# A change to a kernel

A Trainium2 kernel in raw Bass. Each change is traced through the code before it is run; then its result is given, and at the end why.

## The inputs

From the reference program:

~~~python
kernel_name = 'mk_dlrm_tower_d1_rec_r8_64daf3'
~~~

The reference program's inputs, by name, type and shape:

~~~text
r_dense_output: float32 [2048, 128]
ids: int32 [2048, 26]
tbl_0: float32 [12500, 128]
tbl_1: float32 [1250, 128]
tbl_2: float32 [125000, 128]
tbl_3: float32 [1000, 128]
tbl_4: float32 [12500, 128]
tbl_5: float32 [1000, 128]
tbl_6: float32 [1000, 128]
tbl_7: float32 [1000, 128]
tbl_8: float32 [1000, 128]
tbl_9: float32 [1250, 128]
tbl_10: float32 [1250, 128]
tbl_11: float32 [1000, 128]
tbl_12: float32 [12500, 128]
tbl_13: float32 [12500, 128]
tbl_14: float32 [1250, 128]
tbl_15: float32 [1000, 128]
tbl_16: float32 [12500, 128]
tbl_17: float32 [12500, 128]
tbl_18: float32 [1000, 128]
tbl_19: float32 [1250, 128]
tbl_20: float32 [1000, 128]
tbl_21: float32 [12500, 128]
tbl_22: float32 [1250, 128]
tbl_23: float32 [12500, 128]
tbl_24: float32 [1250, 128]
tbl_25: float32 [1250, 128]
W_top1: float32 [607, 512]
b_top1: float32 [512]
W_top2: float32 [512, 256]
b_top2: float32 [256]
W_top3: float32 [256, 1]
~~~

## The kernel

This version passes the check below.

~~~python
from contextlib import ExitStack
import concourse.bass as bass
import numpy as np
from concourse import mybir
P = 128
B, D = 2048, 128
TABLES = 26
SLOTS = TABLES + 1
TILES = B // P
BLOCK_TILES = 4
BLOCKS = TILES // BLOCK_TILES
BLOCK = BLOCK_TILES * P
PAIR = 2 * P
ONEHOT_TABLES = [3, 5, 6, 7, 8, 11]
GATHERED = [t for t in range(TABLES) if t not in ONEHOT_TABLES]
ONE, GATH = len(ONEHOT_TABLES), len(GATHERED)
SLOT_TABLES = GATHERED + ONEHOT_TABLES
VOCAB = 1000
CHUNKS = 8
CHUNK_ROWS = VOCAB // CHUNKS
HALF = CHUNKS // 2
HALVES = 2
ONEHOT_BUFFERS = 3
UNITS_OH = 2 * ONE
FILLS = UNITS_OH // 2
START_FILLS = ONE // 2 + 1
assert ONE == 6, "the order of the steps below counts on it"
BESIDE = [ONE - 2, ONE - 4]
TR_SLOTS = 1 + GATH
TR_GROUPS = [range(s, min(s + 4, TR_SLOTS)) for s in range(0, TR_SLOTS, 4)]
SHARE = 4
STRIDE = P // SHARE
SIDE = SLOTS - 1
ROWS = STRIDE * (SHARE - 1) + SIDE
QUADS = P // SHARE
GRAM_UNIT = 8
UNITS = QUADS // GRAM_UNIT
PAIRS = SLOTS * (SLOTS - 1) // 2
COLUMNS = -(-(PAIRS + 1) // 3) * 3
KP = COLUMNS // 3
H1, H2 = 512, 256
N1 = H1 // P
PARTS = {False: {1: (0, BLOCK_TILES)}, True: {0: (0, 2), 1: (2, 2)}}
PAIR_UNITS = 4
SPLIT_PRODUCTS = [(0, 0), (1, 0), (0, 1)]
BANKS = 3
def turns(last):
    single, double = [], []
    for h in range(2):
        v = h * ONE
        gathers = not (last and h == 1)
        single += [("slots", 2 * h, g) for g in range(len(TR_GROUPS))]
        single += [("onehot", v + x) for x in range(2) if gathers]
        single += [("slots", 2 * h + 1, g) for g in range(len(TR_GROUPS))]
        single += [("onehot", v + x) for x in range(2, ONE) if gathers]
        double += [("gram", t, u) for t in (2 * h, 2 * h + 1) for u in range(UNITS)]
        if h in PARTS[last]:
            first, tiles = PARTS[last][h]
            single += [("pairsT", first, k) for k in range(3)] + [("h2", first, m) for m in range(tiles // 2)]
            double += [("pairs", first, n) for n in range(PAIR_UNITS)] + [("h1", first, n) for n in range(2)]
    mailboxes = {f"bank{k}": single[k::BANKS] for k in range(BANKS)}
    return mailboxes | {f"banks{k}": double[k::2] for k in range(2)}
USES = {last: turns(last) for last in (False, True)}
MAILBOXES = list(USES[False])
MAILBOX_OF = {last: {use: m for m in MAILBOXES for use in USES[last][m]} for last in (False, True)}
START_USES = {m: len(range(int(m[-1]), ONE, BANKS)) if m.startswith("bank") and m[:5] != "banks" else 0
              for m in MAILBOXES}
def pair_base(g):
    return g * (g - 1) // 2
def unit_slots(n):
    slots = list(range(8 * n + 1, min(8 * n + 9, SLOTS)))
    half = len(slots) // 2
    return [(g, k if k < half else 4 + k - half) for k, g in enumerate(slots)]
def build(nc, dense, ids, ids_t, tables, w1, w2, b2, w3, y):
    f32, f32r, f16, i32 = mybir.dt.float32, mybir.dt.float32r, mybir.dt.float16, mybir.dt.int32
    ALU = mybir.AluOpType
    ACT = mybir.ActivationFunctionType
    dense_v = dense.rearrange("(p t) d -> p t d", t=TILES)
    ids_v = ids.rearrange("(p t) f -> p t f", t=TILES)
    ctx = ExitStack()
    with ctx:
        def sb(name, shape, dt=f32):
            return ctx.enter_context(nc.sbuf_tensor(name, shape, dt))
        def sem(name):
            return ctx.enter_context(nc.semaphore(name))
        emb = sb("emb", [P, BLOCK_TILES, TR_SLOTS, D])
        emb_t = sb("emb_t", [P, 2, P, STRIDE])
        staged = sb("staged", [P, 2, P, ONE])
        ids_sb = sb("ids_sb", [P, BLOCK_TILES, TABLES], i32)
        hi = sb("hi", [CHUNK_ROWS, ONE, CHUNKS, D], f32r)
        lo = sb("lo", [CHUNK_ROWS, ONE, CHUNKS, D], f32r)
        onehot = sb("onehot", [CHUNK_ROWS, ONEHOT_BUFFERS, HALF, PAIR], f32r)
        ids_f = sb("ids_f", [ONE, B], f16)
        pick = sb("pick", [ONE, ONE], f16)
        row_i = sb("row_i", [P, CHUNKS], i32)
        row_f = sb("row_f", [P, CHUNKS])
        ident = sb("ident", [P, P])
        gram = sb("gram", [P, BLOCK_TILES, QUADS, SIDE])
        pairs = sb("pairs", [P, SHARE, COLUMNS])
        top_in = sb("top_in", [P, 4, 2, BLOCK], f32r)
        w1_sb = [sb(f"w1_{part}", [P, 4, H1], f32r) for part in ("hi", "lo")]
        w2_sb = [sb(f"w2_{part}", [P, N1, H2], f32r) for part in ("hi", "lo")]
        w3_sb = sb("w3_sb", [P, H2])
        b2_sb = sb("b2_sb", [P, H2])
        h2 = sb("h2", [P, 2, H2])
        y_block = sb("y_block", [P, BLOCK_TILES])
        y_sb = sb("y_sb", [P, TILES])
        dense_in = [top_in[:, 0, a, :] for a in range(2)]
        pairs_in = [top_in[0:KP, 1:4, a, :] for a in range(2)]
        h1_in = [[top_in[:, k, a, :] for k in (1, 2, 0, 3)] for a in range(2)]
        emb_t_row = emb_t[:, :, :, :].rearrange("p a b c -> p (a b c)")
        raw = emb_t_row[0:CHUNK_ROWS, 0:ONE * CHUNKS * D].rearrange("p (k c d) -> p k c d", k=ONE, c=CHUNKS)
        ids_raw = emb_t_row[0:ONE, ONE * CHUNKS * D:ONE * CHUNKS * D + B].bitcast(i32)
        w2_raw = emb[:, 2, :, :].rearrange("p s d -> p (s d)")[:, 0:N1 * H2].rearrange("p (k n) -> p k n", k=N1)
        w1_raw = emb[:, 3, :, :].rearrange("p s d -> p (s d)")[:, 0:5 * H1].rearrange("p (k n) -> p k n", k=5)
        bank_ps = [ctx.enter_context(nc.psum_tensor(f"bank_ps{k}", [P, 4, P], f32)) for k in range(BANKS)]
        ids_ps = ctx.enter_context(nc.psum_tensor("ids_ps", [P, 2, PAIR], f32))
        gram_ps = [ctx.enter_context(nc.psum_tensor(f"gram_ps{k}", [P, GRAM_UNIT, P], f32)) for k in range(2)]
        ids_ready = [sem(f"ids_ready{i}") for i in range(BLOCK_TILES)]
        dense_ready = [sem(f"dense_ready{i}") for i in range(BLOCK_TILES)]
        gathered = [sem(f"gathered{i}") for i in range(BLOCK_TILES)]
        raw_ready = [sem(f"raw_ready{k}") for k in range(ONE)]
        ids_t_ready = sem("ids_t_ready")
        w1_ready = sem("w1_ready")
        w2_ready = sem("w2_ready")
        vectors_ready = sem("vectors_ready")
        hi_made = sem("hi_made")
        lo_made = sem("lo_made")
        ids_f_made = sem("ids_f_made")
        zeroed = sem("zeroed")
        consts_made = sem("consts_made")
        rows_made = sem("rows_made")
        pads_made = sem("pads_made")
        w1_summed = sem("w1_summed")
        w_hi_made = sem("w_hi_made")
        w_lo_made = sem("w_lo_made")
        dense_hi_made = sem("dense_hi_made")
        dense_lo_made = sem("dense_lo_made")
        pairs_hi_made = sem("pairs_hi_made")
        h1_hi_made = sem("h1_hi_made")
        ids_spread = sem("ids_spread")
        onehot_ready = sem("onehot_ready")
        onehot_used = sem("onehot_used")
        moved = sem("moved")
        h2_biased = sem("h2_biased")
        h2_folded = sem("h2_folded")
        y_ready = sem("y_ready")
        y_stored = sem("y_stored")
        gather_begun, spread_begun = sem("gather_begun"), sem("spread_begun")
        full = {m: sem(f"{m}_full") for m in MAILBOXES}
        taken = {m: sem(f"{m}_taken") for m in MAILBOXES}
        takers = {m: 2 if m.startswith("banks") else 1 for m in MAILBOXES}
        def wait_full(eng, at, use):
            b, last = at
            m = MAILBOX_OF[last][use]
            filled = [[x for x in USES[z][m] if x[0] != "onehot"] for z in (False, last)]
            eng.wait_ge(full[m], b * len(filled[0]) + (filled[1].index(use) + 1))
        def takes(at, use, more):
            b, last = at
            m = MAILBOX_OF[last][use]
            return b * (takers[m] * len(USES[False][m])) \
                + takers[m] * (START_USES[m] + USES[last][m].index(use) + more)
        def wait_empty(eng, at, use):
            eng.wait_ge(taken[MAILBOX_OF[at[1]][use]], takes(at, use, 1))
        def wait_taken(eng, at, use):
            eng.wait_ge(taken[MAILBOX_OF[at[1]][use]], takes(at, use, 2))
        def halves(at, v):
            return at[0] * (HALVES * UNITS_OH) + HALVES * (ONE + v)
        def bank(at, use):
            m = MAILBOX_OF[at[1]][use]
            return bank_ps[int(m[-1])], full[m], taken[m]
        def banks(at, use):
            m = MAILBOX_OF[at[1]][use]
            return gram_ps[int(m[-1])], full[m], taken[m]
        def row(ps):
            return ps.rearrange("n g c -> n (g c)")
        block = ctx.enter_context(nc.Block())
        def load_raw(eng, k):
            table = tables[ONEHOT_TABLES[k]].rearrange("(p c) d -> p c d", c=CHUNKS)
            for rows in (slice(0, 112), slice(112, CHUNK_ROWS)):
                eng.dma_start(raw[rows, k, :, :], table[rows, :, :]).then_inc(raw_ready[k], 16)
        @block.sync
        def _(sp):
            def load_tile(t, i):
                sp.dma_start(ids_sb[:, i:i + 1, :], ids_v[:, bass.ds(t, 1), :]).then_inc(ids_ready[i], 16)
                sp.dma_start(emb[:, i, 0:1, :], dense_v[:, bass.ds(t, 1), :]).then_inc(dense_ready[i], 16)
            load_tile(0, 0)
            for k in range(1, ONE, 2):
                load_raw(sp, k)
            load_tile(1, 1)
            sp.dma_start(w2_raw, w2.rearrange("(k p) n -> p k n", p=P)).then_inc(w2_ready, 16)
            sp.dma_start(w1_raw[:, 3, :], w1[0:D, :]).then_inc(w1_ready, 16)
            sp.dma_start(w1_raw[:, 4, :], w1[D + COLUMNS:D + COLUMNS + D, :]).then_inc(w1_ready, 16)
            sp.dma_start(w1_raw[0:KP, 0:3, :], w1[D:D + COLUMNS, :].rearrange("(k p) n -> p k n", p=KP))\
              .then_inc(w1_ready, 16)
            for i, parts in ((2, 1), (3, 3)):
                sp.wait_ge(w_hi_made, parts)
                sp.wait_ge(w_lo_made, parts)
                load_tile(i, i)
            with sp.Fori(1, BLOCKS) as b:
                for i in range(BLOCK_TILES):
                    wait_taken(sp, (b - 1, False), ("slots", i, len(TR_GROUPS) - 1))
                    load_tile(b * BLOCK_TILES + i, i)
            sp.wait_ge(y_ready, BLOCKS + 1)
            sp.dma_start(y.rearrange("(p t) o -> p (t o)", t=TILES), y_sb[:, :]).then_inc(y_stored, 16)
            sp.wait_ge(y_stored, 16)
        @block.gpsimd
        def _(pool):
            pool.memset(ident[:, :], 0.0).then_inc(zeroed, 1)
            pool.memset(pick[:, :], 0.0).then_inc(zeroed, 1)
            pool.iota(row_i[:, :], pattern=[[1, CHUNKS]], base=0, channel_multiplier=CHUNKS).then_inc(consts_made, 1)
            pool.wait_ge(zeroed, 2)
            pool.affine_select(out=ident[:, :], in_=ident[:, :], compare_op=ALU.not_equal, fill=1.0, base=0,
                               pattern=[[-1, P]], channel_multiplier=1).then_inc(consts_made, 1)
            pool.affine_select(out=pick[:, :], in_=pick[:, :], compare_op=ALU.not_equal, fill=1.0, base=0,
                               pattern=[[-1, ONE]], channel_multiplier=1).then_inc(consts_made, 1)
            with pool.Fori(0, BLOCKS) as b:
                for i in range(BLOCK_TILES):
                    pool.wait_ge(ids_ready[i], b * 16 + 16)
                    pool.sem_inc(gather_begun, 1)
                    for s, t in enumerate(GATHERED):
                        pool.indirect_dma_start(
                            emb[:, i, 1 + s, :], None, tables[t],
                            bass.IndirectOffsetOnAxis(ap=ids_sb[:, i, t:t + 1], axis=0),
                        ).then_inc(gathered[i], 16)
        @block.scalar
        def _(act):
            act.dma_start(ids_raw, ids_t).then_inc(ids_t_ready, 16)
            for k in range(0, ONE, 2):
                load_raw(act, k)
            act.dma_start(b2_sb[:, :], b2.rearrange("(a n) -> a n", a=1).to_broadcast([P, H2])).then_inc(vectors_ready, 16)
            act.dma_start(w3_sb[:, :], w3.rearrange("(a n) o -> a (n o)", a=1).to_broadcast([P, H2]))\
               .then_inc(vectors_ready, 16)
            for k in range(ONE):
                act.wait_ge(raw_ready[k], 32)
                act.activation(hi[:, k, :, :], raw[:, k, :, :], ACT.Copy).then_inc(hi_made, 1)
            def stage(ps, u, free):
                act.activation(staged[:, :, :, u], ps[:, 0:2, :], ACT.Copy).then_inc(free, 1)
            for u in range(ONE):
                act.wait_ge(onehot_used, HALVES * (u + 1))
                stage(bank_ps[u % BANKS], u, taken[f"bank{u % BANKS}"])
            act.wait_ge(w2_ready, 16)
            act.activation(w2_sb[0][:, :, :], w2_raw, ACT.Copy).then_inc(w_hi_made, 1)
            act.wait_ge(w1_ready, 3 * 16)
            act.activation(w1_sb[0][0:KP, 0:3, :], w1_raw[0:KP, 0:3, :], ACT.Copy).then_inc(w_hi_made, 1)
            act.wait_ge(w1_summed, 1)
            act.activation(w1_sb[0][:, 3, :], w1_raw[:, 3, :], ACT.Copy).then_inc(w_hi_made, 1)
            act.wait_ge(pads_made, 3)
            def run_block(at):
                def take_onehot(v):
                    ps, _, free = bank(at, ("onehot", v))
                    act.wait_ge(onehot_used, halves(at, v + 1))
                    stage(ps, v % ONE, free)
                def move_staged(i):
                    act.activation(emb_t[:, i % 2, :, TR_SLOTS:SLOTS], staged[:, i % 2, :, :], ACT.Copy)\
                       .then_inc(moved, 1)
                def take_slots(i):
                    for g, slots in enumerate(TR_GROUPS):
                        use = ("slots", i, g)
                        ps, _, free = bank(at, use)
                        wait_full(act, at, use)
                        if g == 0:
                            act.activation(dense_in[0][:, i * P:(i + 1) * P], ps[:, 0, :], ACT.Copy)\
                               .then_inc(dense_hi_made, 1)
                        n = len(slots)
                        act.activation(emb_t[:, i % 2, :, slots[0]:slots[0] + n],
                                       ps[:, 0:n, :].rearrange("d f p -> d p f"), ACT.Copy).then_inc(free, 1)
                def take_gram(i, u):
                    use = ("gram", i, u)
                    ps, _, free = banks(at, use)
                    wait_full(act, at, use)
                    for j in (0, 1):
                        last = act.activation(
                            gram[STRIDE * j:STRIDE * j + SIDE, i, u * GRAM_UNIT:(u + 1) * GRAM_UNIT, :],
                            ps[STRIDE * j:STRIDE * j + SIDE, :, j * SIDE:(j + 1) * SIDE], ACT.Copy)
                    last.then_inc(free, 1)
                def take_pairs(first, tiles):
                    lanes = tiles * QUADS
                    for n in range(PAIR_UNITS):
                        use = ("pairs", first, n)
                        ps, _, free = banks(at, use)
                        wait_full(act, at, use)
                        for g, place in (x for x in unit_slots(n) if x[1] < 4):
                            last = act.activation(
                                pairs[0:lanes, :, pair_base(g):pair_base(g + 1)],
                                ps[0:lanes, place, :].rearrange("q (j f) -> q j f", j=SHARE)[:, :, 0:g], ACT.Copy)
                        last.then_inc(free, 1)
                def split_first_in(first, tiles):
                    lanes = tiles * QUADS
                    for k in range(3):
                        use = ("pairsT", first, k)
                        ps, _, _ = bank(at, use)
                        wait_full(act, at, use)
                        act.activation(pairs_in[0][:, k, 0:tiles * P].rearrange("k (q j) -> k q j", j=SHARE),
                                       ps[0:KP, :, 0:lanes].rearrange("k j q -> k q j"), ACT.Copy)\
                           .then_inc(pairs_hi_made, 1)
                def first_relu(first, tiles):
                    for n in range(2):
                        use = ("h1", first, n)
                        ps, _, _ = banks(at, use)
                        wait_full(act, at, use)
                        for k in range(2):
                            act.activation(h1_in[0][2 * n + k][:, 0:tiles * P],
                                           row(ps[:, 4 * k:4 * k + 4, :])[:, 0:tiles * P], ACT.Relu)\
                               .then_inc(h1_hi_made, 1)
                for h in range(2):
                    i, v = 2 * h, h * ONE
                    more = not (at[1] and h == 1)
                    top = h in PARTS[at[1]]
                    take_slots(i)
                    wait_taken(act, at, ("slots", i, len(TR_GROUPS) - 1))
                    move_staged(i)
                    move_staged(i + 1)
                    if more:
                        act.wait_ge(moved, at[0] * BLOCK_TILES + (i + 2))
                        take_onehot(v)
                    take_gram(i, 0)
                    take_gram(i, 1)
                    if more:
                        take_onehot(v + 1)
                    take_gram(i, 2)
                    take_slots(i + 1)
                    take_gram(i, 3)
                    beside = BESIDE[h] if more else 0
                    for u in range(UNITS):
                        if u < beside:
                            take_onehot(v + 2 + u)
                        take_gram(i + 1, u)
                    if top and not at[1]:
                        take_onehot(v + ONE - 2)
                    if top:
                        take_pairs(*PARTS[at[1]][h])
                        if not at[1]:
                            take_onehot(v + ONE - 1)
                        split_first_in(*PARTS[at[1]][h])
                        first_relu(*PARTS[at[1]][h])
            with act.Fori(0, BLOCKS - 1) as b:
                run_block((b, False))
            run_block((BLOCKS - 1, True))
        @block.vector
        def _(dve):
            dve.wait_ge(ids_t_ready, 16)
            dve.tensor_copy(ids_f[:, :], ids_raw).then_inc(ids_f_made, 1)
            dve.wait_ge(ids_f_made, 1)
            dve.memset(gram[:, :, :, :], 0.0).then_inc(pads_made, 1)
            dve.wait_ge(consts_made, 3)
            dve.tensor_copy(row_f[:, :], row_i[:, :]).then_inc(rows_made, 1)
            dve.wait_ge(rows_made, 1)
            def make_onehot(k, s, n):
                dve.tensor_tensor(
                    onehot[:, n % ONEHOT_BUFFERS, :, :],
                    ids_ps[0:CHUNK_ROWS, k, :].unsqueeze(1).to_broadcast([CHUNK_ROWS, HALF, PAIR]),
                    row_f[0:CHUNK_ROWS, s * HALF:(s + 1) * HALF].unsqueeze(2)
                    .to_broadcast([CHUNK_ROWS, HALF, PAIR]),
                    ALU.is_equal).then_inc(onehot_ready, 1)
            for u in range(ONE):
                dve.wait_ge(hi_made, u + 1)
                dve.tensor_tensor(lo[:, u, :, :], raw[:, u, :, :], hi[:, u, :, :].bitcast(f32), ALU.subtract)\
                   .then_inc(lo_made, 1)
                dve.wait_ge(ids_spread, u // 2 + 1)
                for s in range(HALVES):
                    n = HALVES * u + s
                    if n >= ONEHOT_BUFFERS:
                        dve.wait_ge(onehot_used, n + 1 - ONEHOT_BUFFERS)
                    make_onehot(u % 2, s, n)
            dve.wait_ge(lo_made, ONE)
            dve.memset(emb_t[:, :, :, SLOTS:STRIDE], 0.0).then_inc(pads_made, 1)
            dve.memset(pairs[:, :, PAIRS:PAIRS + 1], 1.0)
            dve.memset(pairs[:, :, PAIRS + 1:COLUMNS], 0.0).then_inc(pads_made, 1)
            def next_onehot(at, v, s):
                if v >= (ONE if at[1] else UNITS_OH + 2):
                    return
                if v % 2 == 0 and s == 0:
                    dve.wait_ge(ids_spread, at[0] * FILLS + (START_FILLS + v // 2))
                dve.wait_ge(onehot_used, halves(at, v) + (s + 1 - ONEHOT_BUFFERS))
                make_onehot(v % 2, s, HALVES * (ONE + v) + s)
            next_onehot((0, False), 0, 0)
            next_onehot((0, False), 0, 1)
            next_onehot((0, False), 1, 0)
            dve.wait_ge(w_hi_made, 1)
            dve.tensor_tensor(w2_sb[1][:, :, :], w2_raw, w2_sb[0][:, :, :].bitcast(f32), ALU.subtract)\
               .then_inc(w_lo_made, 1)
            dve.wait_ge(w1_ready, 3 * 16)
            dve.tensor_tensor(w1_raw[:, 3, :], w1_raw[:, 3, :], w1_raw[:, 4, :], ALU.add).then_inc(w1_summed, 1)
            dve.wait_ge(w_hi_made, 2)
            dve.tensor_tensor(w1_sb[1][0:KP, 0:3, :], w1_raw[0:KP, 0:3, :], w1_sb[0][0:KP, 0:3, :].bitcast(f32),
                              ALU.subtract).then_inc(w_lo_made, 1)
            dve.wait_ge(w_hi_made, 3)
            dve.wait_ge(w1_summed, 1)
            dve.tensor_tensor(w1_sb[1][:, 3, :], w1_raw[:, 3, :], w1_sb[0][:, 3, :].bitcast(f32), ALU.subtract)\
               .then_inc(w_lo_made, 1)
            dve.wait_ge(vectors_ready, 2 * 16)
            def run_block(at):
                def take_gram(i, u):
                    use = ("gram", i, u)
                    ps, _, free = banks(at, use)
                    wait_full(dve, at, use)
                    for j in (2, 3):
                        last = dve.tensor_copy(
                            gram[STRIDE * j:STRIDE * j + SIDE, i, u * GRAM_UNIT:(u + 1) * GRAM_UNIT, :],
                            ps[STRIDE * j:STRIDE * j + SIDE, :, j * SIDE:(j + 1) * SIDE])
                    last.then_inc(free, 1)
                def split_dense(i):
                    dve.wait_ge(dense_hi_made, at[0] * BLOCK_TILES + (i + 1))
                    wait_taken(dve, at, ("slots", i, 0))
                    dve.tensor_tensor(dense_in[1][:, i * P:(i + 1) * P], emb_t[:, i % 2, :, 0],
                                      dense_in[0][:, i * P:(i + 1) * P].bitcast(f32), ALU.subtract)\
                       .then_inc(dense_lo_made, 1)
                def take_pairs(first, tiles):
                    lanes = tiles * QUADS
                    for n in range(PAIR_UNITS):
                        use = ("pairs", first, n)
                        ps, _, free = banks(at, use)
                        wait_full(dve, at, use)
                        for g, place in (x for x in unit_slots(n) if x[1] >= 4):
                            last = dve.tensor_copy(
                                pairs[0:lanes, :, pair_base(g):pair_base(g + 1)],
                                ps[0:lanes, place, :].rearrange("q (j f) -> q j f", j=SHARE)[:, :, 0:g])
                        last.then_inc(free, 1)
                def split_first_in(first, tiles):
                    lanes = tiles * QUADS
                    for k in range(3):
                        ps, _, free = bank(at, ("pairsT", first, k))
                        dve.wait_ge(pairs_hi_made, at[0] * 3 + (3 * (first // 2 if at[1] else 0) + k + 1))
                        hi_part, lo_part = (pairs_in[a][:, k, 0:tiles * P].rearrange("k (q j) -> k q j", j=SHARE)
                                            for a in range(2))
                        dve.tensor_tensor(lo_part, ps[0:KP, :, 0:lanes].rearrange("k j q -> k q j"),
                                          hi_part.bitcast(f32), ALU.subtract).then_inc(free, 1)
                def first_relu(first, tiles):
                    for n in range(2):
                        ps, _, free = banks(at, ("h1", first, n))
                        for k in range(2):
                            dve.wait_ge(h1_hi_made, at[0] * 4 + (4 * (first // 2 if at[1] else 0) + 2 * n + k + 1))
                            last = dve.scalar_tensor_tensor(
                                h1_in[1][2 * n + k][:, 0:tiles * P], row(ps[:, 4 * k:4 * k + 4, :])[:, 0:tiles * P],
                                0.0, h1_in[0][2 * n + k][:, 0:tiles * P].bitcast(f32), ALU.max, ALU.subtract)
                        last.then_inc(free, 2)
                def last_layers(first, tiles):
                    for m in range(tiles // 2):
                        use = ("h2", first, m)
                        ps, _, free = bank(at, use)
                        wait_full(dve, at, use)
                        dve.wait_ge(h2_folded, at[0] * BLOCK_TILES + (first + 2 * m + 1))
                        dve.tensor_tensor(h2[:, :, :], ps[:, :, :].rearrange("p (t a) c -> p t (a c)", t=2),
                                          b2_sb[:, :].unsqueeze(1).to_broadcast([P, 2, H2]), ALU.add).then_inc(free, 1)
                        wait_taken(dve, at, use)
                        for k in range(2):
                            tile = first + 2 * m + k
                            dve.scalar_tensor_tensor(h2[:, k, :], h2[:, k, :], 0.0, w3_sb[:, :], ALU.max, ALU.mult,
                                                     accum_out=y_block[:, tile:tile + 1]).then_inc(h2_folded, 1)
                    dve.wait_ge(h2_folded, at[0] * BLOCK_TILES + (first + tiles + 1))
                    dve.tensor_copy(y_sb[:, bass.ds(at[0] * BLOCK_TILES + first, tiles)],
                                    y_block[:, first:first + tiles]).then_inc(y_ready, 1)
                for h in range(2):
                    i, v = 2 * h, h * ONE
                    more = not (at[1] and h == 1)
                    top = h in PARTS[at[1]]
                    def make(*which):
                        for x, s in which:
                            if more:
                                next_onehot(at, v + x, s)
                    split_dense(i)
                    make((1, 1))
                    take_gram(i, 0)
                    make((2, 0))
                    take_gram(i, 1)
                    make((2, 1), (3, 0))
                    take_gram(i, 2)
                    split_dense(i + 1)
                    take_gram(i, 3)
                    make((3, 1))
                    take_gram(i + 1, 0)
                    make((4, 0), (4, 1))
                    if h == 0:
                        make((5, 0))
                        take_gram(i + 1, 1)
                        make((5, 1))
                        take_gram(i + 1, 2)
                        make((6, 0), (6, 1))
                        take_gram(i + 1, 3)
                        make((7, 0))
                    else:
                        take_gram(i + 1, 1)
                        make((5, 0))
                        take_gram(i + 1, 2)
                        take_gram(i + 1, 3)
                        make((5, 1))
                    if top:
                        part = PARTS[at[1]][h]
                        ordinary = not at[1]
                        take_pairs(*part)
                        if ordinary:
                            make((6, 0))
                        split_first_in(*part)
                        if ordinary:
                            make((6, 1), (7, 0))
                        first_relu(*part)
                        last_layers(*part)
            dve.sem_inc(h2_folded, 1)
            with dve.Fori(0, BLOCKS - 1) as b:
                run_block((b, False))
            run_block((BLOCKS - 1, True))
        @block.tensor
        def _(pe):
            for m in MAILBOXES:
                pe.sem_inc(taken[m], takers[m])
            pe.wait_ge(consts_made, 3)
            pe.wait_ge(ids_f_made, 1)
            def spread(k, table, pair):
                return pe.matmul(ids_ps[:, k, :], pick[:, table:table + 1].to_broadcast([ONE, P]), ids_f[:, bass.ds(pair * PAIR, PAIR)],
                                 start=True, stop=True)
            def multiply(ps, u, n):
                for s in range(HALVES):
                    for c in range(HALF):
                        for part in (hi, lo):
                            chunk = s * HALF + c
                            last = pe.matmul(row(ps[:, 0:2, :]), part[:, u, chunk, :],
                                             onehot[:, (n + s) % ONEHOT_BUFFERS, c, :],
                                             start=chunk == 0 and part is hi, stop=chunk == CHUNKS - 1 and part is lo)
                    last.then_inc(onehot_used, 1)
                    if s == 0:
                        yield
            for u in range(ONE):
                if u == 0:
                    spread(0, 0, 0)
                    spread(1, 1, 0).then_inc(ids_spread, 1)
                elif u % 2 and u + 1 < ONE:
                    pe.wait_ge(onehot_ready, HALVES * (u + 1))
                    for k in range(2):
                        if u + 1 + k < ONE:
                            last = spread(k, u + 1 + k, 0)
                    last.then_inc(ids_spread, 1)
                pe.wait_ge(lo_made, u + 1)
                pe.wait_ge(taken[f"bank{u % BANKS}"], u // BANKS + 1)
                pe.wait_ge(onehot_ready, HALVES * u + 1)
                for _ in multiply(bank_ps[u % BANKS], u, HALVES * u):
                    pe.wait_ge(onehot_ready, HALVES * u + 2)
            pe.wait_ge(onehot_ready, HALVES * ONE)
            spread(0, 0, 1)
            spread(1, 1, 1).then_inc(ids_spread, 1)
            pe.wait_ge(pads_made, 3)
            def run_block(at):
                b, is_last = at
                def next_ids(v):
                    pe.wait_ge(onehot_ready, halves(at, v))
                    pe.sem_inc(spread_begun, 1)
                    for k in range(2):
                        if not is_last or v + k < ONE:
                            last = spread(k, (v + k) % ONE, b * 2 + (1 + (v + k) // ONE))
                    last.then_inc(ids_spread, 1)
                def onehot_gather(v):
                    use = ("onehot", v)
                    wait_empty(pe, at, use)
                    pe.wait_ge(onehot_ready, halves(at, v) + 1)
                    for _ in multiply(bank(at, use)[0], v % ONE, HALVES * (ONE + v)):
                        pe.wait_ge(onehot_ready, halves(at, v) + 2)
                def transpose_tile(i):
                    pe.wait_ge(gathered[i], b * (16 * GATH) + 16 * GATH)
                    pe.wait_ge(dense_ready[i], b * 16 + 16)
                    for g, slots in enumerate(TR_GROUPS):
                        use = ("slots", i, g)
                        ps, ready, _ = bank(at, use)
                        wait_empty(pe, at, use)
                        for s in slots:
                            last = pe.transpose(ps[:, s - slots[0], :], emb[:, i, s, :], ident[:, :])
                        last.then_inc(ready, 1)
                def gram_products(i, u):
                    use = ("gram", i, u)
                    ps, ready, _ = banks(at, use)
                    if u == 0:
                        for g in range(len(TR_GROUPS))[-BANKS:]:
                            wait_taken(pe, at, ("slots", i, g))
                        pe.wait_ge(moved, b * BLOCK_TILES + i + 1)
                    wait_empty(pe, at, use)
                    for k in range(GRAM_UNIT):
                        first = (u * GRAM_UNIT + k) * SHARE
                        quad = emb_t[:, i % 2, first:first + SHARE, :]
                        last = pe.matmul(ps[0:ROWS, k, 0:SHARE * SIDE], quad.rearrange("d j f -> d (j f)")[:, 0:ROWS],
                                         quad[:, :, 1:SLOTS], start=True, stop=True)
                    last.then_inc(ready, 1)
                def turn_products(first, tiles):
                    for u in (UNITS - 2, UNITS - 1):
                        wait_taken(pe, at, ("gram", first + tiles - 1, u))
                    for n in range(PAIR_UNITS):
                        use = ("pairs", first, n)
                        ps, ready, _ = banks(at, use)
                        wait_empty(pe, at, use)
                        for g, place in unit_slots(n):
                            last = pe.transpose(
                                ps[0:tiles * QUADS, place, :],
                                gram[:, first:first + tiles, :, g - 1].rearrange("f t q -> f (t q)"), ident[:, :])
                        last.then_inc(ready, 1)
                def turn_pairs(first, tiles):
                    lanes = tiles * QUADS
                    for n in (PAIR_UNITS - 2, PAIR_UNITS - 1):
                        wait_taken(pe, at, ("pairs", first, n))
                    for k in range(3):
                        use = ("pairsT", first, k)
                        ps, ready, _ = bank(at, use)
                        wait_empty(pe, at, use)
                        for j in range(SHARE):
                            last = pe.transpose(ps[0:KP, j, 0:lanes], pairs[0:lanes, j, k * KP:(k + 1) * KP],
                                                ident[0:lanes, 0:lanes])
                        last.then_inc(ready, 1)
                def first_layer(first, tiles):
                    cols = tiles * P
                    out = [row(banks(at, ("h1", first, n // 2))[0][:, 4 * (n % 2):4 * (n % 2) + 4, :])[:, 0:cols]
                           for n in range(N1)]
                    pe.wait_ge(w_lo_made, 3)
                    pe.wait_ge(dense_lo_made, b * BLOCK_TILES + (first + tiles))
                    for n in range(N1):
                        for w, x in SPLIT_PRODUCTS:
                            pe.matmul(out[n], w1_sb[w][:, 3, n * P:(n + 1) * P], dense_in[x][:, first * P:first * P + cols],
                                      start=(w, x) == (0, 0), stop=False)
                    for k in range(3):
                        wait_taken(pe, at, ("pairsT", first, k))
                        for n in range(N1):
                            for w, x in SPLIT_PRODUCTS:
                                last = pe.matmul(out[n], w1_sb[w][0:KP, k, n * P:(n + 1) * P],
                                                 pairs_in[x][:, k, 0:cols],
                                                 start=False, stop=k == 2 and (w, x) == SPLIT_PRODUCTS[-1])
                            if k == 2 and n % 2:
                                last.then_inc(banks(at, ("h1", first, n // 2))[1], 1)
                def second_layer(first, tiles):
                    for m in range(tiles // 2):
                        wait_empty(pe, at, ("h2", first, m))
                    for t in range(2):
                        for half in range(2):
                            if t == 0:
                                wait_taken(pe, at, ("h1", first, half))
                            for m in range(tiles // 2):
                                ps, ready, _ = bank(at, ("h2", first, m))
                                s = (2 * m + t) * P
                                for k in (2 * half, 2 * half + 1):
                                    for w, x in SPLIT_PRODUCTS:
                                        last = pe.matmul(row(ps[:, 2 * t:2 * t + 2, :]), h1_in[x][k][:, s:s + P],
                                                         w2_sb[w][:, k, :], start=k == 0 and (w, x) == (0, 0),
                                                         stop=k == N1 - 1 and (w, x) == SPLIT_PRODUCTS[-1])
                                if t == 1 and half == 1:
                                    last.then_inc(ready, 1)
                for h in range(2):
                    i, v = 2 * h, h * ONE
                    more = not (is_last and h == 1)
                    top = h in PARTS[is_last]
                    transpose_tile(i)
                    if more:
                        onehot_gather(v)
                    gram_products(i, 0)
                    if more:
                        next_ids(v + 2)
                    gram_products(i, 1)
                    if more:
                        onehot_gather(v + 1)
                    gram_products(i, 2)
                    transpose_tile(i + 1)
                    gram_products(i, 3)
                    beside = BESIDE[h] if more else 0
                    for u in range(UNITS):
                        if u == 1 and more:
                            next_ids(v + 4)
                        if u == 3 and h == 0 and not is_last:
                            next_ids(v + 6)
                        if u < beside:
                            onehot_gather(v + 2 + u)
                        gram_products(i + 1, u)
                    if top and not is_last:
                        onehot_gather(v + ONE - 2)
                    if top:
                        turn_products(*PARTS[is_last][h])
                        if not is_last:
                            next_ids(UNITS_OH)
                            onehot_gather(v + ONE - 1)
                        turn_pairs(*PARTS[is_last][h])
                        first_layer(*PARTS[is_last][h])
                        second_layer(*PARTS[is_last][h])
            with pe.Fori(0, BLOCKS - 1) as b:
                run_block((b, False))
            run_block((BLOCKS - 1, True))
def kernel(**inputs):
    import concourse.bacc as bacc
    from concourse.bass_utils import run_bass_kernel_spmd
    nc = bacc.Bacc("TRN2", target_bir_lowering=False, num_devices=1)
    arrays = {}
    def give(name, a):
        a = np.ascontiguousarray(a)
        arrays[name] = a
        return nc.dram_tensor(name, a.shape, mybir.dt.from_np(a.dtype), kind="ExternalInput").ap()
    ids = np.asarray(inputs["ids"])
    w1 = np.asarray(inputs["W_top1"])
    slot_feature = [0] + [1 + t for t in SLOT_TABLES]
    order = []
    for g in range(1, SLOTS):
        for f in range(g):
            i, j = sorted((slot_feature[f], slot_feature[g]))
            order.append(D + i * SLOTS - i * (i + 1) // 2 + j - i - 1)
    w1 = np.concatenate([w1[:D], w1[order], np.asarray(inputs["b_top1"])[None],
                         np.zeros((COLUMNS - PAIRS - 1, H1), w1.dtype), w1[D + PAIRS:]])
    ids_t = ids[:, ONEHOT_TABLES].reshape(P, TILES, ONE).transpose(2, 1, 0).reshape(ONE, B)
    args = [give("dense", inputs["r_dense_output"]), give("ids", ids), give("ids_t", ids_t)]
    args.append([give(f"table{t}", inputs[f"tbl_{t}"]) for t in range(TABLES)])
    args += [give("w1", w1), give("w2", inputs["W_top2"]),
             give("b2", inputs["b_top2"]), give("w3", inputs["W_top3"])]
    y = nc.dram_tensor("y", (B, 1), mybir.dt.float32, kind="ExternalOutput").ap()
    build(nc, *args, y)
    r = run_bass_kernel_spmd(nc, [arrays], core_ids=[0])
    return r.results[0]["y"]
~~~

## The check

Each version is built for the chip and then run in the instruction-level simulator with its race detector on. The run must end, and the outputs must be finite and agree with the reference within bounds. A version can fail by a data race, a semaphore race, a deadlock, NaN or inf, wrong values, a read of memory that it has not written, or a refusal by the build. The simulator fills memory that was never written with NaN and refuses most reads of bytes that still belong to an earlier tile.

## Change 1, to the kernel above

~~~diff
--- before.py
+++ after.py
@@ -29,9 +29,9 @@
 TR_SLOTS = 1 + GATH
 TR_GROUPS = [range(s, min(s + 4, TR_SLOTS)) for s in range(0, TR_SLOTS, 4)]
 SHARE = 4
-STRIDE = P // SHARE
 SIDE = SLOTS - 1
-ROWS = STRIDE * (SHARE - 1) + SIDE
+ROWS = SLOTS * SHARE - 1
+COPIES = [(j, SLOTS * j // 32 * 32, SLOTS * j + SIDE) for j in reversed(range(SHARE))]
 QUADS = P // SHARE
 GRAM_UNIT = 8
 UNITS = QUADS // GRAM_UNIT
@@ -84,7 +84,7 @@
         def sem(name):
             return ctx.enter_context(nc.semaphore(name))
         emb = sb("emb", [P, BLOCK_TILES, TR_SLOTS, D])
-        emb_t = sb("emb_t", [P, 2, P, STRIDE])
+        emb_t = sb("emb_t", [P, 2, P, SLOTS])
         staged = sb("staged", [P, 2, P, ONE])
         ids_sb = sb("ids_sb", [P, BLOCK_TILES, TABLES], i32)
         hi = sb("hi", [CHUNK_ROWS, ONE, CHUNKS, D], f32r)
@@ -95,7 +95,7 @@
         row_i = sb("row_i", [P, CHUNKS], i32)
         row_f = sb("row_f", [P, CHUNKS])
         ident = sb("ident", [P, P])
-        gram = sb("gram", [P, BLOCK_TILES, QUADS, SIDE])
+        gram = sb("gram", [ROWS, BLOCK_TILES, QUADS, SIDE])
         pairs = sb("pairs", [P, SHARE, COLUMNS])
         top_in = sb("top_in", [P, 4, 2, BLOCK], f32r)
         w1_sb = [sb(f"w1_{part}", [P, 4, H1], f32r) for part in ("hi", "lo")]
@@ -110,7 +110,7 @@
         h1_in = [[top_in[:, k, a, :] for k in (1, 2, 0, 3)] for a in range(2)]
         emb_t_row = emb_t[:, :, :, :].rearrange("p a b c -> p (a b c)")
         raw = emb_t_row[0:CHUNK_ROWS, 0:ONE * CHUNKS * D].rearrange("p (k c d) -> p k c d", k=ONE, c=CHUNKS)
-        ids_raw = emb_t_row[0:ONE, ONE * CHUNKS * D:ONE * CHUNKS * D + B].bitcast(i32)
+        ids_raw = gram[0:ONE, :, :, :].bitcast(i32).rearrange("p t q g -> p (t q g)")[:, 0:B]
         w2_raw = emb[:, 2, :, :].rearrange("p s d -> p (s d)")[:, 0:N1 * H2].rearrange("p (k n) -> p k n", k=N1)
         w1_raw = emb[:, 3, :, :].rearrange("p s d -> p (s d)")[:, 0:5 * H1].rearrange("p (k n) -> p k n", k=5)
         bank_ps = [ctx.enter_context(nc.psum_tensor(f"bank_ps{k}", [P, 4, P], f32)) for k in range(BANKS)]
@@ -130,7 +130,7 @@
         zeroed = sem("zeroed")
         consts_made = sem("consts_made")
         rows_made = sem("rows_made")
-        pads_made = sem("pads_made")
+        columns_made = sem("columns_made")
         w1_summed = sem("w1_summed")
         w_hi_made = sem("w_hi_made")
         w_lo_made = sem("w_lo_made")
@@ -245,7 +245,7 @@
             act.activation(w1_sb[0][0:KP, 0:3, :], w1_raw[0:KP, 0:3, :], ACT.Copy).then_inc(w_hi_made, 1)
             act.wait_ge(w1_summed, 1)
             act.activation(w1_sb[0][:, 3, :], w1_raw[:, 3, :], ACT.Copy).then_inc(w_hi_made, 1)
-            act.wait_ge(pads_made, 3)
+            act.wait_ge(columns_made, 1)
             def run_block(at):
                 def take_onehot(v):
                     ps, _, free = bank(at, ("onehot", v))
@@ -269,10 +269,9 @@
                     use = ("gram", i, u)
                     ps, _, free = banks(at, use)
                     wait_full(act, at, use)
-                    for j in (0, 1):
-                        last = act.activation(
-                            gram[STRIDE * j:STRIDE * j + SIDE, i, u * GRAM_UNIT:(u + 1) * GRAM_UNIT, :],
-                            ps[STRIDE * j:STRIDE * j + SIDE, :, j * SIDE:(j + 1) * SIDE], ACT.Copy)
+                    for j, start, end in COPIES:
+                        last = act.activation(gram[start:end, i, u * GRAM_UNIT:u * GRAM_UNIT + GRAM_UNIT // 2, :],
+                                              ps[start:end, 0:GRAM_UNIT // 2, j * SIDE:(j + 1) * SIDE], ACT.Copy)
                     last.then_inc(free, 1)
                 def take_pairs(first, tiles):
                     lanes = tiles * QUADS
@@ -283,7 +282,7 @@
                         for g, place in (x for x in unit_slots(n) if x[1] < 4):
                             last = act.activation(
                                 pairs[0:lanes, :, pair_base(g):pair_base(g + 1)],
-                                ps[0:lanes, place, :].rearrange("q (j f) -> q j f", j=SHARE)[:, :, 0:g], ACT.Copy)
+                                ps[0:lanes, place, 0:SHARE * SLOTS].rearrange("q (j f) -> q j f", j=SHARE)[:, :, 0:g], ACT.Copy)
                         last.then_inc(free, 1)
                 def split_first_in(first, tiles):
                     lanes = tiles * QUADS
@@ -342,7 +341,6 @@
             dve.wait_ge(ids_t_ready, 16)
             dve.tensor_copy(ids_f[:, :], ids_raw).then_inc(ids_f_made, 1)
             dve.wait_ge(ids_f_made, 1)
-            dve.memset(gram[:, :, :, :], 0.0).then_inc(pads_made, 1)
             dve.wait_ge(consts_made, 3)
             dve.tensor_copy(row_f[:, :], row_i[:, :]).then_inc(rows_made, 1)
             dve.wait_ge(rows_made, 1)
@@ -364,9 +362,8 @@
                         dve.wait_ge(onehot_used, n + 1 - ONEHOT_BUFFERS)
                     make_onehot(u % 2, s, n)
             dve.wait_ge(lo_made, ONE)
-            dve.memset(emb_t[:, :, :, SLOTS:STRIDE], 0.0).then_inc(pads_made, 1)
             dve.memset(pairs[:, :, PAIRS:PAIRS + 1], 1.0)
-            dve.memset(pairs[:, :, PAIRS + 1:COLUMNS], 0.0).then_inc(pads_made, 1)
+            dve.memset(pairs[:, :, PAIRS + 1:COLUMNS], 0.0).then_inc(columns_made, 1)
             def next_onehot(at, v, s):
                 if v >= (ONE if at[1] else UNITS_OH + 2):
                     return
@@ -395,10 +392,9 @@
                     use = ("gram", i, u)
                     ps, _, free = banks(at, use)
                     wait_full(dve, at, use)
-                    for j in (2, 3):
-                        last = dve.tensor_copy(
-                            gram[STRIDE * j:STRIDE * j + SIDE, i, u * GRAM_UNIT:(u + 1) * GRAM_UNIT, :],
-                            ps[STRIDE * j:STRIDE * j + SIDE, :, j * SIDE:(j + 1) * SIDE])
+                    for j, start, end in COPIES:
+                        last = dve.tensor_copy(gram[start:end, i, u * GRAM_UNIT + GRAM_UNIT // 2:(u + 1) * GRAM_UNIT, :],
+                                               ps[start:end, GRAM_UNIT // 2:GRAM_UNIT, j * SIDE:(j + 1) * SIDE])
                     last.then_inc(free, 1)
                 def split_dense(i):
                     dve.wait_ge(dense_hi_made, at[0] * BLOCK_TILES + (i + 1))
@@ -415,7 +411,7 @@
                         for g, place in (x for x in unit_slots(n) if x[1] >= 4):
                             last = dve.tensor_copy(
                                 pairs[0:lanes, :, pair_base(g):pair_base(g + 1)],
-                                ps[0:lanes, place, :].rearrange("q (j f) -> q j f", j=SHARE)[:, :, 0:g])
+                                ps[0:lanes, place, 0:SHARE * SLOTS].rearrange("q (j f) -> q j f", j=SHARE)[:, :, 0:g])
                         last.then_inc(free, 1)
                 def split_first_in(first, tiles):
                     lanes = tiles * QUADS
@@ -538,7 +534,7 @@
             pe.wait_ge(onehot_ready, HALVES * ONE)
             spread(0, 0, 1)
             spread(1, 1, 1).then_inc(ids_spread, 1)
-            pe.wait_ge(pads_made, 3)
+            pe.wait_ge(columns_made, 1)
             def run_block(at):
                 b, is_last = at
                 def next_ids(v):
@@ -587,8 +583,9 @@
                         wait_empty(pe, at, use)
                         for g, place in unit_slots(n):
                             last = pe.transpose(
-                                ps[0:tiles * QUADS, place, :],
-                                gram[:, first:first + tiles, :, g - 1].rearrange("f t q -> f (t q)"), ident[:, :])
+                                ps[0:tiles * QUADS, place, 0:ROWS],
+                                gram[:, first:first + tiles, :, g - 1].rearrange("f t q -> f (t q)"),
+                                ident[0:ROWS, 0:ROWS])
                         last.then_inc(ready, 1)
                 def turn_pairs(first, tiles):
                     lanes = tiles * QUADS
~~~

### Trace

1. The hunks in order.
- Constants: `STRIDE` goes, `ROWS = SLOTS * SHARE - 1` = 107, and `COPIES` is new.
- `emb_t` becomes [128, 2, 128, 27] and `gram` becomes [107, 4, 32, 26].
- `ids_raw` moves from the tail of `emb_t` to `gram` rows 0..5.
- `pads_made` (3 increments) becomes `columns_made` (1 increment).
- ScalarE `take_gram` now copies four partition ranges for k = 0..3 of a unit. VectorE copies the same ranges for k = 4..7. Previously each engine took two j values for all eight k.
- Both `take_pairs` read columns `0:108` as (4, 27).
- The memsets of `gram` and of the `emb_t` padding go.
- The `turn_products` transpose takes 107 partitions and writes columns `0:ROWS`, with `ident[0:ROWS, 0:ROWS]`.

2. Does `raw` still fit? A row of `emb_t` is 2·128·27 = 6912 floats. `raw` takes 6·8·128 = 6144. The old `ids_raw` would have ended at 8192, which no longer fits, hence the move. A row of `gram` is 4·32·26 = 3328, and `ids_raw` takes 2048. The DMA writes [6, 2048] int32 into a bitcast of the same width. SBUF use shrinks, so space is not a concern.

3. Can `gram` be overwritten before `ids_raw` is read? The only reader is `dve.tensor_copy(ids_f[:, :], ids_raw).then_inc(ids_f_made, 1)`. PE runs `pe.wait_ge(ids_f_made, 1)` before any matmul. Both writers of `gram` wait for a `gram` mailbox that PE fills later. The DMA write precedes the read through `ids_t_ready` 16. This closes.

4. Removed waits. The `pads_made` increments also told ScalarE and PE that the VectorE reads of `raw` were over. `columns_made` is incremented after `dve.wait_ge(lo_made, ONE)`, by the second `pairs` memset. ScalarE waits for it before `run_block`, so `emb_t` writes follow the `lo` reads, and its own `hi` reads precede `lo_made`. The two `pairs` memsets are adjacent on VectorE: column 351, then 352..353. The first has no semaphore. Its reader is PE, much later, and the old code had the same pair before a later wait. PE reads `pairs` only after VectorE has taken all `pairs` units, and those takes follow on the same queue.

5. Gram matmul. The stationary operand is `quad` viewed as (j f), columns 0..106. Row 27j+f is sample j, slot f. The moving operand is `quad[:, :, 1:SLOTS]`, 4·26 = 104 columns. With slots packed, (j f) is contiguous. Every one of the 27 slots is written, slots 0..20 by `take_slots` and 21..26 by `move_staged`. No padding remains to hold NaN. One product writes [107, 104] at a 128-column place, and four places fill a 2 KiB bank.

6. `COPIES` by hand, in the order the loop takes them:
- j=3: rows 64..106, column block 3.
- j=2: rows 32..79, block 2.
- j=1: rows 0..52, block 1.
- j=0: rows 0..25, block 0.
If the writes land in this order, rows 0..25 hold j=0, rows 26..52 j=1, rows 53..79 j=2 and rows 80..106 j=3. The needed rows are 27j to 27j+25: 0..25, 27..52, 54..79, 81..106. All are right. Rows 26, 53 and 80 are finite surplus. Row 106 exists, so all 107 rows are written and the removed memset is not missed.

7. Transpose back. `gram[:, ..., g - 1]` has 107 partitions and `ident[0:107, 0:107]` matches. The output has columns 0..106. `take_pairs` slices `0:108` and views it as j, f, then takes `[:, :, 0:g]` with g at most 26. The highest column read is 81+25 = 106. Column 107 is cut off by `0:g`. Pair values match the old layout, so the `w1` order stays right.

8. PSUM banks in `take_gram`. `gram_ps` is [128, 8, 128] float32, which is 4 KiB or two banks. ScalarE now reads places 0..3 (bank one) and VectorE places 4..7 (bank two). They work in different banks. The free count is still one increment per engine on a mailbox with two takers.

9. Shared `gram` bytes between engines: ScalarE writes quads u·8..u·8+3, VectorE u·8+4..u·8+7. They are disjoint.

10. Start partitions are 0, 32 and 64, with counts 26, 53, 48 and 43. The range from 32 with 48 partitions crosses a quadrant boundary at 64. The Trainium skill does not say whether such a range is limited, so a refusal by the build remains an open possibility.

11. The overlap of step 6, as a hazard. Rows 64..79 are written by j=3 and then by j=2, 32..52 by j=2 then j=1, and 0..25 by j=1 then j=0. They are the same free bytes each time. Inside `for j, start, end in COPIES` there is no wait, and only `last.then_inc(free, 1)` follows. What orders the writes? The queue starts the instructions in order. The skill's VectorE page says the drain between operations is a start-to-start gap and not a data-visibility fence.

12. Does the passing code lean on queue order for an adjacent overwrite? `dve.wait_ge(lo_made, ONE)` stands before the memset of `emb_t` padding whose bytes VectorE itself has just read as `raw`. `dve.wait_ge(h2_folded, ...)` stands before VectorE rewrites `h2`, which it wrote itself. `act.wait_ge(moved, ...)` stands before ScalarE rewrites `staged`, which it read itself. Each guards a same-engine overwrite. The old `take_gram` wrote disjoint rows, so it needed none.

13. Do the new writes get an indirect order? Between j=3 and j=2 of one unit no semaphore travels at all. On both engines, in every unit from the first, the two overlapping writes are adjacent and unguarded. Across units and blocks the order goes through PE as before.

14. Weighing. Mailbox counts are unchanged, so a deadlock is unlikely. Values are right if writes land in order. The build could object to the range from partition 32, but nothing printed establishes that. The fault most supported by the lines is the write-after-write on `gram`, which the race detector would meet at the first `take_gram`. The forecast is a data race. A pass remains possible if the detector counts in-order writes of one engine as ordered.

Verdict before the run: it fails with a data race (chance of passing: 36 in 100).

### Result

The version was refused by the build.

~~~text
AssertionError: Activation input 0 (gram_ps0) accesses 48 partitions starting at partition 32; an SBUF/PSUM operand of a non-DMA instruction must start at partition 0 (up to 128 partitions), 64 (up to 64) or 32 or 96 (up to 32)
  line 226, in build: @block.scalar
  line 337, in _: run_block((b, False))
  line 316, in run_block: take_gram(i, 0)
  line 273, in take_gram: last = act.activation(gram[start:end, i, u * GRAM_UNIT:u * GRAM_UNIT + GRAM_UNIT // 2, :],
~~~

## Trying a fix

Step 10 named it: the refused 48 partitions from 32 are the `j=2` entry of `COPIES`, which both engines use. Rounding down to 64 gives legal starts 0 and 64. Disjoint ranges cannot reach the packed rows, so the overlapping writes of step 11 remain and each needs a completion wait.

~~~diff
--- before.py
+++ after.py
@@ -32,5 +32,5 @@
 SIDE = SLOTS - 1
 ROWS = SLOTS * SHARE - 1
-COPIES = [(j, SLOTS * j // 32 * 32, SLOTS * j + SIDE) for j in reversed(range(SHARE))]
+COPIES = [(j, SLOTS * j // 64 * 64, SLOTS * j + SIDE) for j in reversed(range(SHARE))]
 QUADS = P // SHARE
 GRAM_UNIT = 8
@@ -128,4 +128,6 @@
         lo_made = sem("lo_made")
         ids_f_made = sem("ids_f_made")
+        act_layered = sem("act_layered")
+        dve_layered = sem("dve_layered")
         zeroed = sem("zeroed")
         consts_made = sem("consts_made")
@@ -165,4 +167,6 @@
         def wait_taken(eng, at, use):
             eng.wait_ge(taken[MAILBOX_OF[at[1]][use]], takes(at, use, 2))
+        def layers(at, i, u, j):
+            return at[0] * (BLOCK_TILES * UNITS * (SHARE - 1)) + ((i * UNITS + u) * (SHARE - 1) + SHARE - 1 - j)
         def halves(at, v):
             return at[0] * (HALVES * UNITS_OH) + HALVES * (ONE + v)
@@ -271,4 +275,7 @@
                     wait_full(act, at, use)
                     for j, start, end in COPIES:
+                        if j < SHARE - 1:
+                            last.then_inc(act_layered, 1)
+                            act.wait_ge(act_layered, layers(at, i, u, j))
                         last = act.activation(gram[start:end, i, u * GRAM_UNIT:u * GRAM_UNIT + GRAM_UNIT // 2, :],
                                               ps[start:end, 0:GRAM_UNIT // 2, j * SIDE:(j + 1) * SIDE], ACT.Copy)
@@ -394,4 +401,7 @@
                     wait_full(dve, at, use)
                     for j, start, end in COPIES:
+                        if j < SHARE - 1:
+                            last.then_inc(dve_layered, 1)
+                            dve.wait_ge(dve_layered, layers(at, i, u, j))
                         last = dve.tensor_copy(gram[start:end, i, u * GRAM_UNIT + GRAM_UNIT // 2:(u + 1) * GRAM_UNIT, :],
                                                ps[start:end, GRAM_UNIT // 2:GRAM_UNIT, j * SIDE:(j + 1) * SIDE])
~~~

The ranges become 64..106, 0..79, 0..52 and 0..25, all legal and leaving the same final rows. Three increments per unit, sixteen units per block, match `layers`, and each wait counts only earlier increments of its own engine, so no deadlock arises. Both semaphores end at 192. The remaining risk is another refusal or race in the packed layout that the first refusal hid; a pass is likely. Chance of passing: 86 in 100.

The patched version passed the check.

The run confirms that the ranges from `SLOTS * j // 64 * 64` build and that the counts of `layers` close; the patched version was not run on a chip. It cures the fault on both engines. Each later copy of a unit now waits until the copy before it on the same engine has completed. "each needs a completion wait" is unproven: no run tried the legal ranges without the waits.

## Why change 1 failed

The rule comes from the message: an operand of a non-DMA instruction may cover up to 128 partitions from 0, up to 64 from 64, and up to 32 from 32 or 96. Of the four ranges in `COPIES` only that of j=2 breaks it; j=1 rounds down to 0, where 53 partitions are allowed. Before the change, `STRIDE * j` gave starts 0, 32, 64 and 96 with `SIDE` = 26 partitions each, within every limit.

On a chip. The build refuses this version, so no program exists and nothing reaches a chip.

The trace in hindsight. Step 10 had the right range and then left it as "an open possibility". It tested nothing further: the replaced lines used only 26 partitions from 32, so they were no precedent for 48. Step 14 then ranked a possible race above a refusal that would come before any run.

Steps 11 to 13 named a second hazard: overlapping writes to `gram` on one engine with no wait. Whether the detector would have flagged them was not run, since the build stopped first. The patched version still overlaps: rows 64 to 79 are written by j=3 and then by j=2. It orders each pair through `act_layered` and `dve_layered`, each increment followed by a wait on the same engine. On each engine there are 3 waits per unit and 16 units per block, so 48 per block, as `layers` counts. In that version the writes no longer rest on queue order.

To carry over. When a change alters the partitions of an SBUF or PSUM operand of a non-DMA instruction, write out start and count for every range and compare with the builder's limits: up to 128 from 0, up to 64 from 64, up to 32 from 32 or 96. No other start is allowed. If a start is rounded down and successive copies then overlap, check also what orders them.
